# A change to a kernel

A Trainium2 kernel in raw Bass. Each change is traced through the code before it is run; then its result is given, and at the end why.

## The inputs

From the reference program:

~~~python
kernel_name = 'mk_audio_tower_d4_tok_audfeat512_r4_7ce488'
~~~

The reference program's inputs, by name, type and shape:

~~~text
x: float32 [4, 750, 128]
L0_tok_weight: float32 [128, 384]
L0_tok_bias: float32 [128]
L0_attn_expand: float32 [128, 544]
L0_attn_project: float32 [256, 128]
L0_attn_position_bias_mult: float32 []
L0_ffn_gfc1_w: float32 [128, 128]
L0_ffn_gfc1_b: float32 [128]
L0_ffn_gfc2_w: float32 [8, 128]
L0_ffn_gfc2_b: float32 [8]
L0_ffn_W1: float32 [512, 128]
L0_ffn_b1: float32 [512]
L0_ffn_W2: float32 [128, 512]
L0_ffn_b2: float32 [128]
L0_ffn_ln_g: float32 [128]
L0_ffn_ln_b: float32 [128]
L0_ffn_tv_W1: float32 [8, 512, 128]
L0_ffn_tv_b1: float32 [8, 512]
L0_ffn_tv_W2: float32 [8, 128, 512]
L0_ffn_tv_b2: float32 [8, 128]
L0_ffn_tv_ln_g: float32 [8, 128]
L0_ffn_tv_ln_b: float32 [8, 128]
L1_attn_Wq: float32 [128, 128]
L1_attn_bq: float32 [128]
L1_attn_Wk: float32 [128, 128]
L1_attn_bk: float32 [128]
L1_attn_Wv: float32 [128, 128]
L1_attn_bv: float32 [128]
L1_attn_Wo: float32 [128, 128]
L1_attn_bo: float32 [128]
L1_ffn_gate_Wk: float32 [128, 128]
L1_ffn_gate_bk: float32 [128]
L1_ffn_expert_queries: float32 [8, 128]
L1_ffn_Wqkv: float32 [8, 384, 128]
L1_ffn_bqkv: float32 [8, 384]
L1_ffn_Wo: float32 [8, 128, 128]
L1_ffn_bo: float32 [8, 128]
L1_ffn_g1: float32 [8, 128]
L1_ffn_be1: float32 [8, 128]
L1_ffn_W1: float32 [8, 512, 128]
L1_ffn_bf1: float32 [8, 512]
L1_ffn_W2: float32 [8, 128, 512]
L1_ffn_bf2: float32 [8, 128]
L1_ffn_g2: float32 [8, 128]
L1_ffn_be2: float32 [8, 128]
L2_attn_Wq: float32 [128, 128]
L2_attn_Wk: float32 [128, 128]
L2_attn_Wv: float32 [128, 128]
L2_attn_W1: float32 [16, 256]
L2_attn_b1: float32 [16]
L2_attn_W2: float32 [1, 16]
L2_attn_b2: float32 [1]
L2_ffn_attn_w: float32 [128, 1]
L2_ffn_attn_b: float32 [1]
L2_ffn_gate_w: float32 [128, 8]
L2_ffn_gate_b: float32 [8]
L2_ffn_w1: float32 [8, 128, 512]
L2_ffn_b1: float32 [8, 512]
L2_ffn_w2: float32 [8, 512, 128]
L2_ffn_b2: float32 [8, 128]
L3_attn_Wq: float32 [1024, 128]
L3_attn_Wk: float32 [1024, 128]
L3_attn_Wv: float32 [1024, 128]
L3_attn_Wo: float32 [128, 1024]
L3_ffn_gate_w: float32 [128, 8]
L3_ffn_gate_b: float32 [8]
L3_ffn_w1: float32 [8, 128, 256]
L3_ffn_b1: float32 [8, 256]
L3_ffn_w2: float32 [8, 256, 128]
L3_ffn_b2: float32 [8, 128]
~~~

## The kernel

This version passes the check below. Parts that the changes do not touch are left out, as marked.

~~~python
from contextlib import ExitStack, contextmanager
from dataclasses import dataclass
import concourse.bass as bass
from concourse import mybir
F32 = mybir.dt.float32
BF16 = mybir.dt.bfloat16
ALU = mybir.AluOpType
ACT = mybir.ActivationFunctionType
X = mybir.AxisListType.X
XY = mybir.AxisListType.XY
B, T_IN, D = 4, 750, 128
CONTEXT = 3
T = T_IN - CONTEXT + 1
P = 128
NT = (T + P - 1) // P
TP = NT * P
H0 = 3 * P
HALVES = ((0, H0), (H0, T))
E = 8
# ... lines 20 to 22 left out
FT = F // P
F3 = 256
# ... lines 25 to 31 left out
WQ_BIAS, WQ_END = 384, 386
WR_O, WR_UP, WR_DOWN, WR_BIAS, WR_NORM, WR_END = 0, 128, 640, 1154, 1159, 1161
# ... lines 34 to 36 left out
W4_UP, W4_DOWN, W4_BIAS, W4_END = 0, 256, 512, 515
# ... lines 38 to 53 left out
    at, out = 0, {}
# ... lines 55 to 88 left out
        self.engine, self.per_turn, self.n, self.loops = engine, per_turn, {}, []
    def now(self, name):
        value = self.n.get(name, 0)
        for register, loop in self.loops:
            per = self.per_turn.get((self.engine, loop, name), 0)
            if per:
                value = register * per + value
        return value
    def take(self, name, count=1):
        self.n[name] = self.n.get(name, 0) + count
        return self.now(name)
    @contextmanager
    def loop(self, eng, name, turns, entered):
        before = dict(self.n)
# ... lines 103 to 168 left out
    half, rest = divmod(rest, HALF)
# ... lines 170 to 188 left out
    now, before, after, keys = e < RUN, e > 0, e + 1 < RUN, e + 2 < RUN
# ... lines 190 to 263 left out
TANH_SLOTS = 3
X_SLOT, Y_SLOT = 0, 1
def last_attention_entries():
    out = [("query", 0, None), ("value", 0, None)]
    for e in range(E):
        for u in (5, 3, 4, 0):
            out.append(("score", e, u))
        if e + 1 < E:
            out.append(("query", e + 1, None))
        out.append(("score", e, 1))
        if e + 1 < E:
            out.append(("value", e + 1, None))
        out.append(("score", e, 2))
# ... lines 277 to 285 left out
def slot_before(i):
    return max((j for j in range(i) if slot_of(LAST[j]) == slot_of(LAST[i])), default=None)
def last_attention_cost(i):
    tiles = [last_entry(i - lag)[2] for lag in (0, SPREAD_LAG, WEIGH_LAG)]
    fill, spread, weigh = (0 if u is None else u + 1 for u in tiles)
    more = {"query": 1.4, "value": 1.2}.get(last_entry(i)[0], 0.2)
# ... lines 292 to 297 stand in the diff
        steps += [(("add", u, q), 3.95) for u in range(NT) for q in range(4)]
        steps += [(("add", NT, q), cost) for q, cost in enumerate((3.0, 1.5, 1.5, 4.0))]
        steps += norm_steps("h", *([(("fuse", EARLY), 12.0)] if b == 0 else []))
        return steps + [(("pool", 0), 3.0), (("pool", 1), 4.0), (("pool", 2), 1.5),
                        (("gate", 0), 3.0), (("gate", 1), 3.5)]
    if part == 1:
        steps = []
        for e in range(E):
            steps += [(("up2", e, i), 1.35) for i in range(FT)] + [(("down2", e, i), 2.6) for i in range(2)]
        steps.append((("back2",), 3.0))
        return steps + norm_steps("h", *([(("fuse", LATE), 12.0)] if b == 0 else []))
    if part == 2:
        return [(("last", i), last_attention_cost(i)) for i in range(len(LAST) + WEIGH_LAG)]
    steps = norm_steps("h") + [(("logits",), 1.2)]
    for e in range(E + 1):
        for half in range(2):
# ... lines 314 to 324 stand in the diff
    for b, part in parts:
        steps, done = tail_steps(b, part), 0.0
        whole = sum(cost for _, cost in steps)
        for step, cost in steps:
            out.append(((done + cost / 2) / whole, b, part, step))
            done += cost
    return [(b, part, step) for _, b, part, step in sorted(out, key=lambda entry: entry[0])]
# ... lines 332 to 338 left out
class TailLane:
# ... lines 340 to 343 left out
    xT: object
    QT: object
# ... lines 346 to 361 left out
    gates: object
# ... lines 363 to 365 left out
def audio_tower(nc, A, per_turn):
    with ExitStack() as ctx:
        def sb(name, shape, dt=F32):
            return ctx.enter_context(nc.sbuf_tensor(name, shape, dt))
        S = {name: ctx.enter_context(nc.semaphore(name)) for name in SEMAPHORES}
        ps = ctx.enter_context(nc.psum_tensor("ps", [P, 8, 512], F32))
# ... lines 372 to 379 left out
        xT = sb("xT", [P, TP + CONTEXT - 1])
# ... lines 381 to 387 left out
        QT = sb("QT", [P, 2, TP])
# ... lines 389 to 431 left out
        gates = sb("gates", [P, 8, B * NT])
# ... lines 433 to 469 left out
        fourth_w = shared[:, 0:E * W4_END].rearrange("p (e n) -> p e n", e=E)
# ... lines 471 to 478 left out
        ident, ones = C("ident"), C("ones")
# ... lines 480 to 483 left out
        def tile_of(ap, t):
            return ap[:, t * P:(t + 1) * P]
        def flat(ap):
            return ap[:, :, :].rearrange("p t d -> p (t d)")
# ... lines 488 to 500 left out
        def small(k):
            if k == 0:
                return dict(spread=spread[:, :], hqb=hqb[:, :], top=top[:, :], neg_top=neg_top[:, :],
                            total=total[:, :], rtotal=rtotal[:, :], gating=(lg, lg2, ex, pick, cand, m1[:, 0:NT]),
                            gates=gates[:, :, 0:NT], gcol=gcol[:, :])
            at = 5 * G
            return dict(spread=wr[:, 0:P], hqb=wr[:, P:P + TP // 8], top=wrow[:, at:at + 2],
# ... lines 508 to 510 left out
                        gates=gates[:, :, NT:2 * NT], gcol=wrow[:, at + 20:at + 20 + NT])
# ... lines 512 to 514 left out
        tails = (
# ... lines 516 to 518 left out
            TailLane(1, h=tokens(piece(k_room, 0)), hn=tokens(piece(k_room, 1)), xn=tokens(piece(k_room, 2)),
                     xT=piece(k_room, 3), QT=(piece(q_room, 1), piece(q_room, 2)),
# ... lines 521 to 525 left out
        def planes4(lane, e, f):
            return (flat(lane.V[0]), flat(lane.V[1]), lane.probs[0], lane.probs[1])[2 * (e % 2) + f]
        def slot_banks(entry):
            return (2, 3) if slot_of(entry) == Y_SLOT else (0, 2)
        def slot_ap(entry, keys):
            first, end = slot_banks(entry)
# ... lines 532 to 548 left out
        def _(sp):
# ... lines 550 to 568 left out
            def load_x(b):
                lane = lanes[b % LANES]
                sp.wait_ge(S["x_free"], n.take("x_free"))
                sp.dma_start(lane.xT[:, 0:T_IN], A["xT"][b, :, :]).then_inc(S[f"x_loaded{lane.k}"], 16)
            def spill(first):
                for b in range(first, first + LANES):
                    sp.wait_ge(S["h_ready"], n.take("h_ready"))
                    sp.dma_start(saved["h"][b, :, :], flat(lanes[b % LANES].h)).then_inc(S["h_spilled"], 16)
                    if b + LANES < B:
                        load_x(b + LANES)
                for b in range(first, first + LANES):
                    sp.wait_ge(S["front_done"], n.take("front_done"))
                    sp.dma_start(saved["xn"][b, :, :], flat(lanes[b % LANES].xn)).then_inc(S["front_spilled"], 16)
                    sp.dma_start(saved["xT"][b, :, :], lanes[b % LANES].xT_).then_inc(S["front_spilled"], 16)
# ... lines 583 to 585 left out
            def spill_merged(b):
                sp.wait_ge(S["merged"], n.take("merged"))
                sp.dma_start(saved["h"][b, :, :], flat(h)).then_inc(S["merged_spilled"], 16)
                sp.wait_ge(S["merged_spilled"], n.take("merged_spilled", 16))
            def load_hn(b):
                sp.dma_start(flat(tails[b % 2].hn), saved["h"][b, :, :]).then_inc(S[f"hn_loaded_{b % 2}"], 16)
# ... lines 592 to 599 left out
            def experts():
                for e in range(-1, RUN + 1):
# ... lines 602 to 605 left out
                    for what, *at in expert_steps(e):
                        n.take("ring_done", ENTRIES.get(what, 0))
                        if what == "values" and at[1] == 1:
# ... lines 609 to 614 left out
                            if first_of_stage(x + 1):
                                sp.dma_start(xT_, saved["xT"][batch_of(x + 1), :, :]).then_inc(S["xt_loaded"], 16)
                            if first_of_stage(e - 1):
                                spill_merged(batch_of(e - 2))
                                sp.dma_start(flat(h), saved["h"][batch_of(e - 1), :, :]).then_inc(S["h_loaded"], 16)
# ... lines 620 to 626 left out
                        elif what == "merge" and at[1] == 0 and e < RUN:
                            sp.wait_ge(S["wr_free"], n.take("wr_free"))
                            load_wr(e)
                            if first_of_stage(e):
                                sp.wait_ge(S["base_ready"], n.now("base_ready"))
                                sp.dma_start(flat(xn), saved["xn"][batch_of(e), :, :]).then_inc(S["base_loaded"], 16)
# ... lines 633 to 661 left out
            sp.dma_start(fourth_w, A["l4"].rearrange("e p n -> p e n")).then_inc(S["fourth_loaded"], 16)
# ... lines 663 to 672 left out
        def _(pool):
# ... lines 674 to 695 left out
            def affine(buf, scale, bias, done):
# ... lines 697 to 699 left out
                pool.drain().then_inc(S[done], 1)
# ... lines 701 to 746 left out
        def _(pe):
# ... lines 748 to 762 left out
            def feat(blocks, rhs, wait=True):
                base = n.now("feat_done")
                i = 0
                for w in blocks:
                    m = w.shape[1]
                    for lo, hi in HALVES:
                        if i >= 4:
                            pe.wait_ge(S["feat_done"], base + (i - 3))
                        pe.matmul(ps[0:m, i % 4, 0:hi - lo], w, rhs[:, lo:hi], start=True, stop=True)\
                            .then_inc(S["feat_ready"], 1)
                        i += 1
                n.take("feat_done", i)
                if wait:
                    pe.wait_ge(S["feat_done"], n.now("feat_done"))
            def tok(tiles, products, done, width=D):
                base = n.now(done)
                for t in range(tiles):
                    if t >= 4:
                        pe.wait_ge(S[done], base + (t - 3))
# ... lines 782 to 785 left out
                pe.wait_ge(S[done], n.take(done, tiles))
# ... lines 787 to 830 left out
            def fuse(heads):
                base, at = n.now("fuse_done"), {}
                for i, (what, e) in enumerate(fuse_steps(heads)):
                    w, out = third_w[:, e, :], ps[:, i % 4, :]
                    at[what, e] = i
                    if i >= 4:
                        pe.wait_ge(S["fuse_done"], base + (i - 3))
# ... lines 838 to 840 left out
                    else:
                        pe.wait_ge(S["fuse_done"], base + (at["turned", e] + 1))
# ... lines 843 to 848 left out
            def experts():
# ... lines 850 to 858 left out
                def pair():
# ... lines 860 to 863 left out
                    first = 2 + 2 * ((turns["pair"] - 1) % 2)
# ... lines 865 to 916 left out
                def turned(src, ready, key):
                    pe.wait_ge(S[ready], n.take(ready))
# ... lines 919 to 1015 left out
            def front(lane):
                x_loaded, operand_ready = f"x_loaded{lane.k}", f"operand_ready{lane.k}"
                xT_ = lane.xT_
                def operand():
                    pe.wait_ge(S[operand_ready], n.take(operand_ready))
# ... lines 1021 to 1077 left out
            def tail():
                base = {}
                def operand(k):
                    pe.wait_ge(S[f"operand_ready_{k}"], n.take(f"operand_ready_{k}"))
# ... lines 1082 to 1090 left out
                def done(k, count):
                    if count > 0:
                        pe.wait_ge(S[f"feat_done_{k}"], base[k] + count)
                def mixed(lane, k, part):
# ... lines 1095 to 1098 left out
                    for i in range(4 * part, 4 * part + 4):
                        done(k, i - 2)
                        out = ps[:, 5 + i % 3, :]
                        if i < 6:
                            lo, hi = HALVES[i % 2]
                            pe.matmul(out[:, 0:hi - lo], C(("hq2", "hk2", "q2")[i // 2]), lane.xT[:, lo:hi],
                                      start=True, stop=True).then_inc(S[f"feat_ready_{k}"], 1)
                        else:
# ... lines 1107 to 1109 left out
                            mm.then_inc(S[f"tok_ready_{k}"], 1)
# ... lines 1111 to 1138 left out
                def add(lane, k, u, q):
                    if u == 0:
                        if q == 1:
                            done(k, 6)
                            pe.wait_ge(S[f"tok_done_{k}"], n.take(f"tok_done_{k}", 2))
# ... lines 1144 to 1166 left out
                def pool(lane, k, i):
                    if i == 0:
                        x_copied(k)
                        pe.wait_ge(S[f"heads_done_{k}"], n.take(f"heads_done_{k}"))
                        for half, (lo, hi) in enumerate(HALVES):
                            pe.matmul(ps[:, 5 + half, 0:hi - lo], pool_w[:, :], lane.xT[:, lo:hi], start=True, stop=True)\
                                .then_inc(S[f"feat_ready_{k}"], 1)
                        n.take(f"feat_done_{k}", 2)
                    elif i == 2:
                        operand(k)
                        pe.matmul(ps[:, 7, 0:8], lane.spread, C("gate_w2"), start=True, stop=True)\
                            .then_inc(S[f"tok_ready_{k}"], 1)
                def job(k, i, bank, terms, half):
                    lo, hi = HALVES[half]
                    for c, (w, rhs) in enumerate(terms):
                        mm = pe.matmul(ps[:, bank, 0:hi - lo], w, rhs[:, lo:hi], start=(c == 0),
                                       stop=(c == len(terms) - 1))
                    mm.then_inc(S[f"feat_ready_{k}"], 1)
                def second(lane, k, what, e, i):
                    w, first = wts[:, e % 2, :], 2 * (FT + 1) * e
                    if e == 0 and what == "up2" and i == 0:
                        pe.wait_ge(S[f"feat_done_{k}"], n.now(f"feat_done_{k}"))
                        pe.wait_ge(S[f"tok_done_{k}"], n.take(f"tok_done_{k}"))
# ... lines 1190 to 1204 left out
                def back2(k):
                    operand(k)
                    for half in range(2):
                        for t in range(3):
                            mm = pe.transpose(ps[:, 5 + half, t * P:(t + 1) * P], tile_of(sum2, 3 * half + t), ident)
                        mm.then_inc(S[f"tok_ready_{k}"], 1)
                    n.take(f"tok_done_{k}", 2)
                def last(lane, k, i):
                    if i == 0:
                        x_copied(k)
                        pe.wait_ge(S[f"tok_done_{1 - k}"], n.now(f"tok_done_{1 - k}"))
                        pe.wait_ge(S[f"feat_done_{1 - k}"], n.now(f"feat_done_{1 - k}"))
                        base["slot", k] = n.now(f"slot_done_{k}")
                    def slot_done(entry):
                        pe.wait_ge(S[f"slot_done_{k}"], base["slot", k] + entry + 1)
                    at = i - SPREAD_LAG
                    turned_tiles = last_entry(at)[2] + 1 if last_entry(at)[0] == "score" else 0
                    def spread(half):
                        for j in range(3 * half, min(3 * half + 3, turned_tiles)):
                            mm = pe.transpose(ps[:, SPREAD_BANK, (j % 3) * P:(j % 3 + 1) * P],
                                              last_probs(lane, at)[:, j * P:(j + 1) * P], ident)
# ... lines 1226 to 1249 left out
                    first = slot_banks(entry)[0]
                    if what == "query":
                        for half, (lo, hi) in enumerate(HALVES):
                            mm = pe.matmul(ps[:, first + half, 0:hi - lo], fused[:, e, 0:P], lane.xT[:, lo:hi],
                                           start=True, stop=True)
                    elif what == "value":
                        for t in range(NT):
                            mm = pe.matmul(ps[:, first + t // 3, t % 3 * P:(t % 3 + 1) * P], tile_of(lane.xT, t),
                                           fused[:, e, P:2 * P], start=True, stop=True)
                    elif what == "score":
# ... lines 1260 to 1262 left out
                        for a in range(keys // width):
                            pe.matmul(ps[:, first + a, 0:width], tile_of(lane.QT[e % 2], u),
                                      lane.xT[:, a * width:(a + 1) * width], start=True, stop=False,
# ... lines 1266 to 1268 left out
                        mm = pe.matmul(ps[:, first + keys // width - 1, lo:hi], identb[:, :], maskb[:, 2 * P:2 * P + left],
# ... lines 1270 to 1273 left out
                    if i == len(LAST) + WEIGH_LAG - 1:
                        n.take(f"heads_done_{k}")
                def logits(lane, k):
                    x_copied(k)
                    for t in range(NT):
# ... lines 1279 to 1308 stand in the diff
                        turn(lane, k, 0 if part == 3 else 5)
                    elif what == "mixed":
                        mixed(lane, k, *at)
                    elif what == "add":
                        add(lane, k, *at)
                    elif what == "pool":
# ... lines 1315 to 1322 left out
                        second(lane, k, what, *at)
                    elif what == "back2":
                        back2(k)
                    elif what == "last":
                        last(lane, k, *at)
                    elif what == "logits":
# ... lines 1329 to 1336 stand in the diff
            n = Tally("scalar", per_turn)
            def turned(dst):
                act.wait_ge(S["turned1"], n.take("turned1"))
                act.activation(dst[:, H0:T], ps[:, 5, 0:T - H0], ACT.Copy).then_inc(S["copied1"], 1)
            def turned_x(lane):
                for half, (lo, hi) in enumerate(HALVES):
                    act.wait_ge(S["xn_turned"], n.take("xn_turned"))
                    act.activation(lane.xT_[:, lo:hi], ps[:, 4 + half, 0:hi - lo], ACT.Copy)\
                        .then_inc(S["xn_copied"], 1)
            def feat(blocks, half_sum=half_sum):
                i = 0
                for func, dst, opts in blocks:
                    for half, (lo, hi) in enumerate(HALVES):
                        act.wait_ge(S["feat_ready"], n.take("feat_ready"))
                        more = {"accum_out": half_sum[:, half:half + 1]} if "sums" in opts else {}
                        for out in [dst] + opts.get("also", []):
                            last = act.activation(out[:, lo:hi], ps[0:dst.shape[0], i % 4, 0:hi - lo], func,
                                                  bias=opts.get("bias", 0.0), scale=opts.get("scale", 1.0), **more)
                        last.then_inc(S["feat_done"], 1)
                        i += 1
# ... lines 1357 to 1359 left out
            def values(dst, tiles=NT):
                for t in range(tiles):
                    act.wait_ge(S["tok_ready"], n.take("tok_ready"))
                    act.activation(dst[:, t, :], ps[:, 4 + t % 4, 0:D], ACT.Copy).then_inc(S["tok_done_a"], 1)
            def attention(spec):
                def exponentials(u):
# ... lines 1366 to 1369 left out
                    act.activation(dst, src, ACT.Exp, bias=neg_top[:, u % 2:u % 2 + 1],
                                   scale=1.0 if spec.mask else spec.scale,
                                   accum_out=total[:, u % 4:u % 4 + 1]).then_inc(S["probs_ready"], 1)
                def copy_half(u):
                    tiles = len(key_tiles(spec.keys(u)))
                    if tiles > 3:
                        act.wait_ge(S["turned1"], n.take("turned1"))
                        act.activation(flat(probsT[:, 3:tiles, :]), ps[:, 5, 0:(tiles - 3) * P], ACT.Copy)\
# ... lines 1378 to 1387 left out
            def fuse(heads):
                for i, (what, e) in enumerate(fuse_steps(heads)):
                    act.wait_ge(S["fuse_ready"], n.take("fuse_ready"))
                    dst = natural[:, e % 2, :] if what == "turned" else fused[:, e, :]
                    act.activation(dst, ps[:, i % 4, 0:dst.shape[1]], ACT.Copy).then_inc(S["fuse_done"], 1)
            def experts():
# ... lines 1394 to 1417 left out
                def lifts(half):
                    lo, hi = HALVES[half]
                    act.wait_ge(S["group_ready"], n.take("group_ready"))
                    act.activation(lift[:, lo:hi], ps[:, 6, 0:hi - lo], ACT.Copy).then_inc(S["lifted"], 1)
                def keys(x, i):
# ... lines 1423 to 1426 left out
                    bias = wq[:, WQ_BIAS + i // 2:WQ_BIAS + i // 2 + 1]
# ... lines 1428 to 1443 left out
                for e in range(-1, RUN + 1):
                    for what, *at in expert_steps(e):
# ... lines 1446 to 1457 left out
                        elif what == "turn_x1":
                            halves(attT, ACT.Identity, scale=wr[:, WR_NORM:WR_NORM + 1],
                                   bias=wr[:, WR_NORM + 1:WR_NORM + 2])
# ... lines 1461 to 1468 left out
            act.activation(C("rel"), C("rel"), ACT.Sigmoid, bias=R("mult")).then_inc(S["decay_ready"], 1)
            def front(lane):
                act.wait_ge(S["lane_free"], n.take("lane_free"))
                for t in range(NT):
                    act.wait_ge(S["tok_ready"], n.take("tok_ready"))
                    act.activation(lane.h[:, t, :], ps[:, 4 + t % 4, 0:D], ACT.Relu).then_inc(S["tok_done_a"], 1)
# ... lines 1475 to 1479 left out
                for t in range(NT):
                    act.wait_ge(S["tok_ready"], n.take("tok_ready"))
                    act.activation(lane.y[:, t, :], ps[:, 4 + t % 4, P:2 * P], ACT.Gelu)
                    act.activation(V[:, t, :], ps[:, 4 + t % 4, 0:P], ACT.Copy).then_inc(S["tok_done_a"], 1)
# ... lines 1484 to 1492 left out
                act.activation(lane.merged[:, 0:F], ps[:, 5 + lane.k, :], ACT.Copy).then_inc(S["first_merged"], 1)
# ... lines 1494 to 1511 left out
            def tail():
                used = {}
                def feat(k, dst, src, func, **more):
                    act.wait_ge(S[f"feat_ready_{k}"], n.take(f"feat_ready_{k}"))
                    act.activation(dst, src, func, **more).then_inc(S[f"feat_done_{k}"], 1)
# ... lines 1517 to 1520 left out
                def mixed(lane, k, part):
                    for i in range(4 * part, min(4 * part + 4, 6)):
# ... lines 1523 to 1528 left out
                        else:
                            feat(k, lane.QT[0][:, lo:hi], src, ACT.Copy, scale=float(D) ** -0.5)
                def exponentials(lane, k):
                    act.wait_ge(S[f"max_ready_{k}"], n.take(f"max_ready_{k}"))
                    act.activation(cut(lane.probs[0][:, 0:T], T), ps[:, 5:7, 0:T // 2], ACT.Exp, bias=lane.neg_top[:, 0:1],
                                   accum_out=lane.total[:, 0:1]).then_inc(S[f"probs_ready_{k}"], 1)
                def add(lane, k, u, q):
# ... lines 1536 to 1544 left out
                    for i, (g, _) in enumerate(quad):
                        if q == 1 and u and i == 2:
                            exponentials(lane, k)
                        last = act.activation(tanh_buffers[4 * (s % TANH_SLOTS) + i][:, 0:T], lane.QT[1][:, 0:T], ACT.Tanh,
                                              bias=lane.hqb[:, u * (P // 8) + g:u * (P // 8) + g + 1])
                    if quad:
                        last.then_inc(S["hidden_ready"], 1)
                    elif q == 1:
                        exponentials(lane, k)
                def pool(lane, k, i):
                    if i == 0:
                        for half, (lo, hi) in enumerate(HALVES):
                            feat(k, hid[:, 0, lo:hi], ps[:, 5 + half, 0:hi - lo], ACT.Copy)
                    elif i == 1:
                        act.wait_ge(S[f"logits_ready_{k}"], n.take(f"logits_ready_{k}"))
                        act.activation(hid[:, 1, 0:T], hid[:, 0, 0:T], ACT.Exp, bias=lane.pooled[:, 1:2],
# ... lines 1561 to 1566 left out
                def second(k, what, e, i):
                    first, bias = 2 * (FT + 1) * e, wts[:, e % 2, W2_BIAS:W2_END]
                    if what == "up2":
                        for at in (2 * i, 2 * i + 1):
                            half, f = divmod(at, FT)
                            lo, hi = HALVES[half]
                            feat(k, hid[:, f, lo:hi], ps[:, 4 + (first + at) % 4, 0:hi - lo], ACT.Gelu,
                                 bias=bias[:, f:f + 1])
                    else:
                        lo, hi = HALVES[i]
                        feat(k, outs2[e % 2][:, lo:hi], ps[:, 4 + (first + 2 * FT + i) % 4, 0:hi - lo], ACT.Gelu,
                             bias=bias[:, FT:FT + 1])
                def last(lane, k, i):
                    what, e, u = last_entry(i - SPREAD_LAG)
                    if what == "score" and u >= 3:
                        act.wait_ge(S[f"spread1_{k}"], n.take(f"spread1_{k}"))
                        act.activation(flat(last_probsT(lane, i - SPREAD_LAG)[:, 3:u + 1, :]), ps[:, SPREAD_BANK, 0:(u - 2) * P], ACT.Copy)\
# ... lines 1584 to 1588 left out
                    first = slot_banks(entry)[0]
                    if what == "score":
# ... lines 1591 to 1593 left out
                        act.activation(cut(last_probs(lane, i)[:, 0:keys], keys), slot_ap(entry, keys), ACT.Exp,
                                       bias=lane.neg_top[:, at:at + 1], scale=float(D) ** -0.5,
                                       accum_out=lane.total[:, unit % 4:unit % 4 + 1]).then_inc(S[f"slot_done_{k}"], 1)
                        return
                    act.wait_ge(S[f"slot_ready_{k}"], n.now(f"slot_ready_{k}"))
                    if what == "query":
                        for half, (lo, hi) in enumerate(HALVES):
                            copy = act.activation(lane.QT[e % 2][:, lo:hi], ps[:, first + half, 0:hi - lo], ACT.Copy)
                    else:
# ... lines 1603 to 1618 stand in the diff
                    if what == "turn":
                        turn(lane, k, 0 if part == 3 else 5)
                    elif what == "mixed":
                        mixed(lane, k, *at)
                    elif what == "add":
                        add(lane, k, *at)
                    elif what == "pool":
                        pool(lane, k, *at)
                    elif what == "gate" and at[0] == 0:
                        gate(lane, k, 1 if part == 0 else NT)
                    elif what == "fuse":
                        fuse(at[0])
                    elif what in ("up2", "down2"):
                        second(k, what, *at)
                    elif what == "back2":
# ... lines 1634 to 1641 stand in the diff
            n = Tally("vector", per_turn)
            def over(ap, tiles, width):
                return ap.unsqueeze(1).to_broadcast([P, tiles, width])
            def ready():
                v.drain().then_inc(S["operand_ready"], 1)
            def norm_parts(src, dst, measured=False, lane=lanes[0]):
# ... lines 1648 to 1669 left out
            def turned(dst):
                v.wait_ge(S["turned0"], n.take("turned0"))
                v.tensor_copy(dst[:, 0:H0], ps[:, 4, 0:H0]).then_inc(S["copied0"], 1)
            def tok(tiles, use, done=True):
# ... lines 1674 to 1684 left out
            def attention(spec, dst):
# ... lines 1686 to 1698 left out
                def copy_half(u):
                    tiles = min(3, len(key_tiles(spec.keys(u))))
                    v.wait_ge(S["turned0"], n.take("turned0"))
                    v.tensor_copy(flat(probsT[:, 0:tiles, :]), ps[:, 4, 0:tiles * P]).then_inc(S["copied0"], 1)
# ... lines 1703 to 1760 left out
            def experts():
                turns = {"pair": 0}
                def entry():
                    v.wait_ge(S["peak_ready"], n.take("peak_ready"))
                    turns["pair"] += 1
                    first = 2 + 2 * ((turns["pair"] - 1) % 2)
# ... lines 1767 to 1779 left out
                def divide(g):
# ... lines 1781 to 1786 left out
                    for a in range(2):
                        last = v.tensor_tensor(
# ... lines 1789 to 1793 left out
                    last.then_inc(S["peak_done"], 1)
                    if g == 1:
                        v.drain().then_inc(S["att_ready"], 1)
                def add_product(base):
                    v.wait_ge(S[base], n.take(base))
                    src = entry()
                    halves = [flat(buf).rearrange("p (a n) -> p a n", a=2) for buf in (y, x1)]
                    v.tensor_tensor(halves[0], src[:, :, 0:H0], halves[1], ALU.add).then_inc(S["peak_done"], 1)
                    v.drain()
                def merge(x, i):
# ... lines 1804 to 1811 left out
                    if i == 2:
                        last = v.drain()
                        if x % E == E - 1:
                            last.then_inc(S["merged"], 1)
# ... lines 1816 to 1874 left out
            for i, name in enumerate(("hq2", "hk2", "q2")):
                last = v.tensor_copy(C(name), ps[:, 1, i * P:(i + 1) * P])
            last.then_inc(S["fold_done"], 1)
            def front(lane, b):
                h, xn, x1, y, merged, g8, pooled, half_sum = (lane.h, lane.xn, lane.x1, lane.y, lane.merged, lane.g8,
                                                              lane.pooled, lane.half_sum)
                def ready():
                    v.drain().then_inc(S[f"operand_ready{lane.k}"], 1)
# ... lines 1883 to 1973 left out
            def tail():
                gating = {}
                def ready(k, name="operand_ready"):
                    v.drain().then_inc(S[f"{name}_{k}"], 1)
# ... lines 1978 to 1991 left out
                def turn(lane, k, bank):
                    v.wait_ge(S[f"turned0_{k}"], n.take(f"turned0_{k}"))
                    v.tensor_copy(lane.xT[:, 0:H0], ps[:, bank, 0:H0]).then_inc(S[f"copied0_{k}"], 1)
# ... lines 1995 to 1997 left out
                def mixed(lane, k, part):
                    if part == 0:
                        pairs = flat(lane.probsT).rearrange("p (g j) -> p g j", j=8)
                        parts_of = lane.probs[0].rearrange("p (g j) -> p g j", j=8)
                        for half, (lo, hi) in enumerate(((0, P // 8), (P // 8, TP // 8))):
                            v.wait_ge(S[f"feat_done_{k}"], n.take(f"feat_done_{k}"))
# ... lines 2004 to 2010 left out
                    for i in (6, 7):
                        v.wait_ge(S[f"tok_ready_{k}"], n.take(f"tok_ready_{k}"))
                        some = slice(3 * (i - 6), 3 * (i - 6) + 3)
                        v.tensor_copy(flat(lane.V[0][:, some, :]), ps[:, 5 + i % 3, 0:H0]).then_inc(S[f"tok_done_{k}"], 1)
# ... lines 2015 to 2048 left out
                def pool(lane, k, i):
                    pooled = lane.pooled
                    if i == 0:
                        v.wait_ge(S[f"feat_done_{k}"], n.take(f"feat_done_{k}", 2))
# ... lines 2053 to 2058 left out
                    elif i == 1:
                        v.wait_ge(S[f"exps_ready_{k}"], n.take(f"exps_ready_{k}"))
                        v.tensor_tensor(hid[:, 2, 0:T], hid[:, 1, 0:T], lane.xT[:, 0:T], ALU.mult)
# ... lines 2062 to 2068 left out
                        ready(k)
                    else:
                        v.wait_ge(S[f"tok_ready_{k}"], n.take(f"tok_ready_{k}"))
                        v.tensor_tensor(lane.gating[0][:, 0, :], ps[:, 7, 0:8], R("gate_b2"), ALU.add)\
                            .then_inc(S[f"tok_done_{k}"], 1)
                        v.drain()
                def gate(lane, k, part, i):
                    if i == 0:
                        gating[k] = gating_parts(1 if part == 0 else NT, part == 0, *lane.gating, lane.gates, f"_{k}")
                    next(gating[k])
                def merge2(lane, k, e):
                    column(lane, e, 1)
                    v.wait_ge(S[f"feat_done_{k}"], n.take(f"feat_done_{k}", 2 * (FT + 1)))
# ... lines 2082 to 2087 left out
                def back2(lane, k):
                    merge2(lane, k, E - 1)
                    ready(k)
                    for half in range(2):
                        v.wait_ge(S[f"tok_ready_{k}"], n.take(f"tok_ready_{k}"))
                        some = slice(3 * half, 3 * half + 3)
                        v.tensor_tensor(flat(lane.h[:, some, :]), ps[:, 5 + half, 0:H0], flat(lane.h[:, some, :]), ALU.add)\
                            .then_inc(S[f"tok_done_{k}"], 1)
                    v.drain()
                def last(lane, k, i):
                    what, e, u = last_entry(i - SPREAD_LAG)
                    if what == "score":
                        tiles = min(3, u + 1)
                        v.wait_ge(S[f"spread0_{k}"], n.take(f"spread0_{k}"))
                        v.tensor_copy(flat(last_probsT(lane, i - SPREAD_LAG)[:, 0:tiles, :]),
# ... lines 2103 to 2120 left out
                        v.tensor_scalar(lane.neg_top[:, at:at + 1], lane.top[:, at:at + 1], -float(D) ** -0.5, None,
                                        ALU.mult).then_inc(S[f"max_ready_{k}"], 1)
                    if i == len(LAST) + WEIGH_LAG - 1:
                        v.drain()
                def logits(lane, k):
                    v.wait_ge(S[f"tok_ready_{k}"], n.take(f"tok_ready_{k}"))
# ... lines 2127 to 2139 stand in the diff
                        v.drain()
                v.sem_inc(S["shared_free"], 1)
                for buf in (tails[1].xT, *tails[1].QT, *tails[1].probs):
                    v.memset(buf[:, T:TP], 0.0)
                for b, part, (what, *at) in TAIL:
                    lane, k = tails[b % 2], b % 2
# ... lines 2146 to 2153 left out
                    elif what == "turn":
                        turn(lane, k, 0 if part == 3 else 5)
                    elif what == "mixed":
                        mixed(lane, k, *at)
                    elif what == "add":
                        add(b, lane, k, *at)
                    elif what == "pool":
# ... lines 2161 to 2166 stand in the diff
                        back2(lane, k)
                    elif what == "last":
# ... lines 2169 to 2178 stand in the diff
    import numpy as np
    f32 = np.float32
    def down(w, tiles):
        return w.T.reshape(tiles, P, -1).transpose(1, 0, 2).reshape(P, -1)
    def columns(b, tiles):
        return b.reshape(tiles, P).T
# ... lines 2185 to 2196 left out
    const = {
        "ident": np.eye(P, dtype=f32), "ones": np.ones((P, P), f32),
# ... lines 2199 to 2234 left out
    for e in range(E):
        wq, wk, wv = a["L1_ffn_Wqkv"][e].reshape(3, D, D)
        bq, bk, bv = a["L1_ffn_bqkv"][e].reshape(3, D)
        l1.append(np.concatenate([places_first(wq).T, places_first(wk).T, wv.T,
# ... lines 2239 to 2241 left out
        l1r.append(np.concatenate([bv, a["L1_ffn_bo"][e], a["L1_ffn_g1"][e], a["L1_ffn_be1"][e],
                                   a["L1_ffn_g2"][e], a["L1_ffn_be2"][e]]))
    out = {
# ... lines 2245 to 2249 left out
        "xT": a["x"].transpose(0, 2, 1),
# ... lines 2251 to 2273 left out
~~~

## The check

Each version is built for the chip and then run in the instruction-level simulator with its race detector on. The run must end, and the outputs must be finite and agree with the reference within bounds. A version can fail by a data race, a semaphore race, a deadlock, NaN or inf, wrong values, a read of memory that it has not written, or a refusal by the build. The simulator fills memory that was never written with NaN and refuses most reads of bytes that still belong to an earlier tile.

## Change 1, to the kernel above

~~~diff
--- before.py
+++ after.py
@@ -292,6 +292,7 @@
     return more + 0.22 * fill + 0.16 * spread + 0.25 * weigh
 def norm_steps(source, *between):
     return [(("measure", source), 2.5), *between, (("normalise", source), 3.5), (("turn",), 1.5)]
+BIAS_AT = 4
 def tail_steps(b, part):
     if part == 0:
         steps = norm_steps("hn") + [(("mixed", i), 3.0) for i in range(2)]
@@ -314,11 +315,11 @@
             if e < E:
                 steps.append((("up4", e, half), 1.35))
             if e:
-                steps.append((("back4", e - 1, half), 0.8))
+                steps.append((("down4", e - 1, half), 1.2))
             if e == 0:
                 steps.append((("gate", half), 0.2))
-        if e < E:
-            steps += [(("down4", e, half), 1.3) for half in range(2)]
+            if e == BIAS_AT:
+                steps.append((("bias", half), 0.8))
     return steps + [(("final",), 0.5)]
 def woven(*parts):
     out = []
@@ -1279,30 +1280,53 @@
                         pe.matmul(ps[:, 3, 8 * t:8 * t + 8], onerow, row(R("gate_b3")), start=True, stop=False)
                         mm = pe.matmul(ps[:, 3, 8 * t:8 * t + 8], tile_of(lane.xT, t), C("gate_w3"), start=False, stop=True)
                     mm.then_inc(S[f"tok_ready_{k}"], 1)
+                    n.take(f"tok_done_{k}")
                     base[k] = n.now(f"feat_done_{k}")
-                    n.take(f"feat_done_{k}", 6 * E)
+                    n.take(f"feat_done_{k}", 4 * E)
                 def fourth(lane, k, what, e, half):
-                    w, first, tiles = fourth_w[:, e, :], 6 * e, F3 // P
+                    w, first, tiles = fourth_w[:, e, :], 4 * e, F3 // P
                     if what == "up4":
                         if lane.k == 0 and n.now("fourth_loaded") == 0:
                             pe.wait_ge(S["fourth_loaded"], n.take("fourth_loaded", 16))
                         for f in range(tiles):
                             at = first + 2 * half + f
-                            done(k, at - 2)
-                            job(k, at, at % 3, [(w[:, W4_UP + f * P:W4_UP + (f + 1) * P], lane.xT)], half)
+                            done(k, at - 1)
+                            job(k, at, at % 2, [(w[:, W4_UP + f * P:W4_UP + (f + 1) * P], lane.xT)], half)
                     else:
-                        at = first + 4 + half
-                        done(k, max(first + 2 * (half + 1), at - 2))
-                        job(k, at, at % 3, [(w[:, W4_DOWN + f * P:W4_DOWN + (f + 1) * P], planes4(lane, e, f))
-                                            for f in range(tiles)], half)
-                def back4(lane, k, e, half):
-                    pe.wait_ge(S[f"tok_done_{k}"], n.take(f"tok_done_{k}"))
-                    done(k, 6 * e + 4 + half + 1)
-                    for t in range(3):
-                        mm = pe.transpose(ps[:, 3, t * P:(t + 1) * P], tile_of(lane.QT[e % 2], 3 * half + t), ident)
-                    mm.then_inc(S[f"tok_ready_{k}"], 1)
-                    if (e, half) == (E - 1, 1):
+                        done(k, first + 2 * (half + 1))
+                        out = tokens_bank(k, half)
+                        for i in range(3):
+                            t = 3 * half + i
+                            for f in range(tiles):
+                                mm = pe.matmul(out[:, i * P:(i + 1) * P], tile_of(planes4(lane, e, f), t),
+                                               w[:, W4_DOWN + f * P:W4_DOWN + (f + 1) * P],
+                                               start=(f == 0), stop=(f == tiles - 1))
+                        mm.then_inc(S[f"tok_ready_{k}"], 1)
+                def tokens_bank(k, half):
+                    if n.now(f"tok_done_{k}") > 1:
+                        pe.wait_ge(S[f"tok_done_{k}"], n.now(f"tok_done_{k}") - 1)
+                    n.take(f"tok_done_{k}")
+                    return ps[:, 2 + half, :]
+                def bias(lane, k, i):
+                    if i == 0:
+                        operand(k)
+                        pe.wait_ge(S[f"tok_done_{k}"], n.now(f"tok_done_{k}"))
+                        for half in range(2):
+                            for t in range(3):
+                                mm = pe.transpose(ps[0:E, 2 + half, t * P:(t + 1) * P], lane.gates[:, :, 3 * half + t], ident)
+                            if half == 0:
+                                mm = pe.transpose(ps[0:E, 2, 3 * P:4 * P], fourth_w[:, :, W4_END - 1], ident)
+                            mm.then_inc(S[f"feat_ready_{k}"], 1)
+                        base[k] += 2
+                        n.take(f"feat_done_{k}", 2)
+                        return
+                    done(k, 4 * (BIAS_AT + 1) - 2)
+                    for half in range(2):
                         n.take(f"tok_done_{k}")
+                        for t in range(3):
+                            mm = pe.matmul(ps[:, 2 + half, t * P:(t + 1) * P], tile_of(lane.QT[half][0:E], t),
+                                           lane.QT[0][0:E, 3 * P:4 * P], start=True, stop=True)
+                        mm.then_inc(S[f"tok_ready_{k}"], 1)
                 for b, part, (what, *at) in TAIL:
                     lane, k = tails[b % 2], b % 2
                     if what == "turn":
@@ -1329,8 +1353,8 @@
                         logits(lane, k)
                     elif what in ("up4", "down4"):
                         fourth(lane, k, what, *at)
-                    elif what == "back4":
-                        back4(lane, k, *at)
+                    elif what == "bias":
+                        bias(lane, k, *at)
             tail()
         @block.scalar
         def _(act):
@@ -1603,16 +1627,12 @@
                         copy = act.activation(flat(lane.V[e % 2]).rearrange("p (a n) -> p a n", a=2),
                                               ps[:, first:first + 2, 0:H0], ACT.Copy)
                     copy.then_inc(S[f"slot_done_{k}"], 1)
-                def fourth(lane, k, what, e, half):
+                def fourth(lane, k, e, half):
                     lo, hi = HALVES[half]
                     tiles, bias = F3 // P, fourth_w[:, e, W4_BIAS:W4_END]
-                    if what == "up4":
-                        for f in range(tiles):
-                            feat(k, planes4(lane, e, f)[:, lo:hi], ps[:, (6 * e + 2 * half + f) % 3, 0:hi - lo], ACT.Relu,
-                                 bias=bias[:, f:f + 1])
-                    else:
-                        feat(k, lane.QT[e % 2][:, lo:hi], ps[:, (6 * e + 4 + half) % 3, 0:hi - lo], ACT.Identity,
-                             bias=bias[:, tiles:tiles + 1])
+                    for f in range(tiles):
+                        feat(k, planes4(lane, e, f)[:, lo:hi], ps[:, (4 * e + 2 * half + f) % 2, 0:hi - lo], ACT.Relu,
+                             bias=bias[:, f:f + 1])
                 load_exp()
                 for b, part, (what, *at) in TAIL:
                     lane, k = tails[b % 2], b % 2
@@ -1634,8 +1654,11 @@
                         load_exp()
                     elif what == "last":
                         last(lane, k, *at)
-                    elif what in ("up4", "down4"):
-                        fourth(lane, k, what, *at)
+                    elif what == "up4":
+                        fourth(lane, k, *at)
+                    elif what == "bias" and at[0] == 0:
+                        feat(k, lane.QT[0][0:E, 0:4 * P], ps[0:E, 2, 0:4 * P], ACT.Copy)
+                        feat(k, lane.QT[1][0:E, 0:3 * P], ps[0:E, 3, 0:3 * P], ACT.Copy)
             tail()
         @block.vector
         def _(v):
@@ -2127,13 +2150,13 @@
                     v.tensor_copy(lane.gating[0][:, :, :], ps[:, 3, 0:8 * NT].rearrange("p (t e) -> p t e", e=8))\
                         .then_inc(S[f"tok_done_{k}"], 1)
                     v.drain()
-                def back4(lane, k, e, half):
+                def down4(lane, k, e, half):
                     if half == 0:
                         column(lane, e, NT)
                     v.wait_ge(S[f"tok_ready_{k}"], n.take(f"tok_ready_{k}"))
                     for i in range(3):
                         t = 3 * half + i
-                        last = v.scalar_tensor_tensor(lane.h[:, t, :], ps[:, 3, i * P:(i + 1) * P],
+                        last = v.scalar_tensor_tensor(lane.h[:, t, :], ps[:, 2 + half, i * P:(i + 1) * P],
                                                       lane.gcol[:, t:t + 1], lane.h[:, t, :], ALU.mult, ALU.add)
                     last.then_inc(S[f"tok_done_{k}"], 1)
                     if half:
@@ -2161,6 +2184,8 @@
                         pool(lane, k, *at)
                     elif what == "gate":
                         gate(lane, k, part, *at)
+                        if part == 3 and at[0] == 1:
+                            ready(k)
                     elif what == "up2" and at[0] and at[1] == 1:
                         merge2(lane, k, at[0] - 1)
                     elif what == "back2":
@@ -2169,10 +2194,17 @@
                         last(lane, k, *at)
                     elif what == "logits":
                         logits(lane, k)
-                    elif what == "back4":
-                        back4(lane, k, *at)
+                    elif what == "down4":
+                        down4(lane, k, *at)
+                    elif what == "bias" and at[0] == 1:
+                        for half in range(2):
+                            v.wait_ge(S[f"tok_ready_{k}"], n.take(f"tok_ready_{k}"))
+                            some = slice(3 * half, 3 * half + 3)
+                            v.tensor_tensor(flat(lane.h[:, some, :]), ps[:, 2 + half, 0:H0], flat(lane.h[:, some, :]),
+                                            ALU.add).then_inc(S[f"tok_done_{k}"], 1)
+                        v.drain()
                     elif what == "final":
-                        n.take(f"feat_done_{k}", 6 * E)
+                        n.take(f"feat_done_{k}", 4 * E + 2)
                         v.drain().then_inc(S[f"h_final_{k}"], 1)
             tail()
 def _layout(a):
~~~

### Trace

**Step 1, the hunks in order.**
1. `BIAS_AT = 4`; part 3 steps now run `up4`, then `("down4", e-1, half)`, then `gate`, and at e = 4 `("bias", half)`.
2. PE: `logits` takes `tok_done_k` once and reserves `4 * E` of `feat_done_k`. `fourth` uses banks 0 and 1 for up, and banks 2 and 3, token-major, for down. New `tokens_bank` and `bias`.
3. PE dispatch: `bias` replaces `back4`.
4. ACT: `fourth` handles up only, on banks `% 2`.
5. ACT dispatch: `bias` 0 copies PSUM partitions 0:8 to `QT[0][0:E, 0:512]` and `QT[1][0:E, 0:384]`.
6. DVE: `down4` reads bank `2 + half`; `ready(k)` follows gate 1 in part 3; `bias` 1 adds into `lane.h`; `final` takes `4 * E + 2`.

**Step 2, step order.** For e = 0: up4(0,0), gate 0, up4(0,1), gate 1. For e = 1: up4(1,0), down4(0,0), up4(1,1), down4(0,1). For e = 4: up4(4,0), down4(3,0), bias 0, up4(4,1), down4(3,1), bias 1. For e = 8: down4(7,0), down4(7,1). PE, ACT and DVE walk the same TAIL.

**Step 3, `feat_done` numbering on PE.** `base[k] = n.now(...)`, then 32 are reserved. Jobs 4e+2half+f increment `feat_ready` once each, and ACT's `feat` answers each once. Before bias 0 the jobs issued are 0..17 (e = 0..3 gives 16, up4(4,0) gives 2). Bias 0 increments `feat_ready` twice and ACT answers with two feats. Then `base[k] += 2`. For job 18, `done(k, 17)` waits for old base + 19: jobs 0..16 plus two bias feats are 19 increments, but ACT is in order, so count 19 means jobs 0..17 and the first bias feat. Job 16, the last user of bank 0, is therefore read. Job 19: `done(k, 18)` means all 18 jobs and both bias copies, so job 17's bank 1 is free. Job 0: `done(k,-1)` is skipped by `count > 0`; job 1: `done(k, 0)` is skipped too; job 2: `done(k,1)` means job 0 is read.

**Step 4, do jobs 0 and 1 start on free banks 0 and 1?** Part 3's turn writes bank 0 and the next one; `x_copied(k)` in `logits` precedes both. Before the change banks 0, 1 and 2 were used in the same place with the same skipped waits. Bank 3 is the logits bank. Bank 2 is first written by down4(0,0), after `done(k, 2)`; its earlier user was up4 job 2. Who used bank 2 before that? The part 2 slot (2,3) of this lane. The turn follows `h` being complete through the weigh phase, whose entries need every slot read, and `x_copied` follows the turn. Bank 2 is free.

**Step 5, can the other lane use banks 0 to 3 at that time?** Parts 0 and 1 use banks 4 to 7; `last` begins with waits on `tok_done_{1-k}` and `feat_done_{1-k}` using `n.now`. With 4E+2 in feat, `n.now` counts 32 + 2 if bias ran. Every part 3 step precedes unless woven with part 2; both use low banks, so they cannot be woven. The woven part is 0 or 1, per `turn(lane, k, 0 if part == 3 else 5)`.

**Step 6, `tok_done` on PE.** Let T0 be `n.now` before logits. What values does DVE produce? Logits copy: +1. down4: 16. bias 1: 2. Total 19. PE takes: logits 1, tokens_bank 16, bias i=1 2. Total 19, matching. Formerly `back4` waited after `take`, with a final take: 1 + 16, matching too. At the first tokens_bank, n.now = T0+1. `n.now > 1` guards only a negative or trivial wait; wait for T0: earlier drains. Half 0 writes bank 2, which the logits did not use, so T0 suffices. Take gives T0+2. down4(0,1): wait T0+1, the logits copy done, bank 3 free. down4(1,0): now T0+3, wait T0+2: down4(0,0) read. Correct for alternation.

**Step 7, bias 0 between down4(3,0) and down4(3,1).** Takes so far: 1 + 7 = 8, so `n.now` = T0+8 and the wait is for T0+8: down4(3,0) has been read. Banks 2 and 3 are free. Does DVE reach that without PE's later work? Yes, down4(3,0) needs only its own `tok_ready`. Then transposes fill banks 2 and 3, ACT copies them. Next down4(3,1) writes bank 3: `tokens_bank` waits `tok_done` T0+7, which does not cover ACT's copy of bank 3. However `up4(4,1)` comes between: job 19 waited `done(k, 18)`, which with the raised base is old base + 20, both bias feats. Bank 3 is free of ACT's read. down4(3,1) also waits `done(k, 4*3+4=16)`. Safe on bank 3.

**Step 8, bias 1.** `done(k, 18)`: both copies landed in `QT`. Banks 2 and 3 are then written without a `tok_done` wait inside. Bank 2: last DVE read was down4(3,0), covered at T0+8. ACT's copy of bank 2 is covered. Bank 3: down4(3,1) was just issued by PE, and DVE's `scalar_tensor_tensor` reads bank 3 after it. Bias 1 comes immediately after down4(3,1) in TAIL for this lane. The code is `done(k, 4 * (BIAS_AT + 1) - 2)`, then `for half in range(2): n.take(f"tok_done_{k}")` and matmuls into `ps[:, 2 + half, ...]`. The take alone is no wait. So at half = 1, is there an order between DVE's down4(3,1) read of bank 3 and the PE write? `done` concerns ACT alone. ACT's count of 18 does not depend on DVE's down4(3,1). Does any wait cover it? The last PE wait on `tok_done` was T0+7 in down4(3,1) itself, after T0+8 in bias 0; down4(3,1) raises the DVE count to T0+9, which no one waits for before bank 3 is overwritten.

**Step 9, is step 8 escaped by an intervening wait?** Between down4(3,1) and bias 1, TAIL may weave steps of the other lane, but those wait on lane 1-k semaphores; shared DVE progress could order it by chance, through such waits. The woven order is by fractions. Batches are 4, and the final batch's part 3 probably has no partner, though the `parts` list lines are left out. With no partner, PE goes down4(3,1) matmuls, bias half 0 (three small matmuls, K = 8), then bias half 1 into bank 3. DVE reads bank 3 with three `scalar_tensor_tensor` instructions only after `tok_ready` from down4(3,1). Three 128-column matmuls for half 0 take far less than DVE's three reads, so PE overwrites bank 3 mid-read: unordered, and also a bank conflict under the PSUM page of the Trainium skill, which reports an error for a TensorE write and VectorE read on one bank and quadrant.

**Step 10, recheck of the TAIL order.** The diff shows, within the half loop: up4, down4(e-1, half), gate if e == 0, then `if e == BIAS_AT: steps.append(("bias", half))`. So down4(3,1) precedes bias 1 directly; the finding stands. down4(4,0) afterwards waits `n.now - 1`: takes are 1+8+2 = 11, wait T0+10, the bias half 0 add. Right.

**Step 11, operands of the bias path.** `lane.gates[:, :, 3*half+t]` is [128, 8], strided, and transposed to 8 partitions at `ps[0:E]`. `fourth_w[:, :, W4_END - 1]` is the down bias column, [128, 8], to columns 384:512, giving bias rows by expert. The result is gates.T.T @ bias, the sum over e of g·b. Correct values. `gates` is written by DVE before `ready(k)` at gate 1; PE `operand(k)` at bias 0 takes it. Are other `operand_ready_k` users between them? None in part 3. ACT writes `QT[0][0:8, 0:512]`, columns under TP = 768; QT tiles are no longer used by fourth. The earlier readers, the scores of `last`, are complete.

**Step 12, planes.** planes4 for e uses V[0], V[1] or the probs by parity; up4(e+2) rewrites planes while down4(e) reads them. up4(2,0) follows down4(0,1) on PE, and ACT writes after `feat_ready` of job 8, issued after the down matmuls; in-order matmul completion on PE closes it. Token tile 5 uses columns 640:768, where T = 748; columns 748:768 of probs are zeroed by `v.memset(buf[:, T:TP], 0.0)` for lane 1, and V is written in full by NT tiles. Lane 0's lines are left out.

**Step 13, weighing.** Values, counts and banks 0 to 2 close. The unguarded access is bias half 1 writing bank 3 while DVE still reads down4(3,1). No printed wait closes it, at least for a batch whose part 3 has no woven partner. No deadlock precedes it, since counts agree. Forecast: a data race on PSUM bank 3.

Verdict before the run: it fails with a data race (chance of passing: 8 in 100).

### Result

The version failed with a data race.

~~~text
PsumBankConflict: PSUM bank conflict (core 0): DVE READ(ps) and the earlier PE WRITE(ps) both use PSUM bank 3, partitions 0-31, and nothing orders them: the earlier instruction is PE instruction #14034 and engine DVE is only synchronized with PE instructions through #14024.
Prior Instruction I-23383 :  PE Matmult out=[dt.float32@ps_set+1792:[[4096, 128], [1, 128]]] in=[dt.float32@QT_set+384:[[1536, 8], [1, 128]], dt.float32@QT_set+1024:[[1536, 8], [1, 128]]] start_tensor_calc=True stop_tensor_calc=True tile_size=(32, 128) tile_position=(0, 0)  update:S[tok_ready_0]++1
Current Instruction I-47962 : DVE TensorScalarPtr wait:S[tok_ready_0]>=14 out=[dt.float32@h_set+384:[[768, 128], [1, 128]]] in=[dt.float32@ps_set+1536:[[4096, 128], [1, 128]], dt.float32@gcol_set+3:[[6, 128], [1, 1]], dt.float32@h_set+384:[[768, 128], [1, 128]]] op0=AluOpType.mult reverse0=False op1=AluOpType.add reverse1=False apply_transpose=False is_tensor_scalar_addr=False is_scalar_tensor_tensor=True is_tensor_tensor_scan=False negate_second_output=False 
~~~

## Trying a fix

Step 8 found this: I-23383 is the last bias 1 matmul into bank 3, and I-47962, waiting for `tok_ready_0` >= 14, is `down4(3, 1)` starting its bank 3 reads. The repair is the `tok_done` wait that `tokens_bank` already supplies per half.

~~~diff
--- before.py
+++ after.py
@@ -1323,7 +1323,7 @@
                     done(k, 4 * (BIAS_AT + 1) - 2)
                     for half in range(2):
-                        n.take(f"tok_done_{k}")
+                        out = tokens_bank(k, half)
                         for t in range(3):
-                            mm = pe.matmul(ps[:, 2 + half, t * P:(t + 1) * P], tile_of(lane.QT[half][0:E], t),
+                            mm = pe.matmul(out[:, t * P:(t + 1) * P], tile_of(lane.QT[half][0:E], t),
                                            lane.QT[0][0:E, 3 * P:4 * P], start=True, stop=True)
                         mm.then_inc(S[f"tok_ready_{k}"], 1)
~~~

With T0 as in step 6, half 0 now waits for T0+8 and half 1 for T0+9, which is `down4(3, 1)` read out of bank 3. The count taken stays one per half, so later waits keep their values. The vector engine reaches T0+9 without any bias product, so no deadlock follows. Left-out lines, such as lane 0's padding, could still hide another fault, but the printed counts agree. Chance of passing: 88 in 100.

The patched version passed the check.

The pass confirms that the wait in `tokens_bank` orders the overwrite of bank 3. The patched version was not run on a chip. It cures the fault: half 0's wait for T0+8 repeats bias 0's, and half 1's for T0+9 is the missing one. What it gives up is the overlap of half 1's matmuls with the vector engine's reads of `down4(3, 1)`, which was the fault.

## Why change 1 failed

The rule is that a TensorE write and a VectorE read of one PSUM bank and quadrant need an order. It comes from the message and from the Trainium skill's PSUM page, which makes such an overlap a hardware error in which the read mostly gets wrong data. Before the change each `back4` waited on `tok_done` before refilling bank 3. On a chip the failing version would be exposed whenever the two overlap, and would read the bias product where that write lands first (not run).

The trace in hindsight. The forecast of the race was right. Step 8 decided it, and its counts T0+7, T0+8 and T0+9 recount correctly.

Step 4 is false in "its earlier user was up4 job 2": in the changed code job 2 goes to bank 2 % 2 = 0, and up jobs use banks 0 and 1 alone. Its finding that bank 2 is free leans on the slots of `last`.

Step 9 supposed that the final batch matters, but the message names lane 0, while the last of four batches is lane 1. Its timing comparison had no figures, and its "PE overwrites bank 3 mid-read" does not match the reported pair, in which the last matmul of half 1 is the earlier access and the first read of tile 3 the current one. The result settles the doubt over an order gained by chance through woven steps: for that pair there was none.

Step 5 is false in "Parts 0 and 1 use banks 4 to 7": for batch 0 `tail_steps` puts a `fuse` step in each of these parts, and `fuse` writes `ps[:, i % 4, :]`, banks 0 to 3. Its weaving argument and step 11's statement that the earlier `QT` readers are complete rested on left-out lines.

To carry over. When a step is inserted between producers that alternate over two PSUM banks, list the last reader of each bank and find the wait that covers it. A tally `take` without a `wait_ge` orders nothing, and a wait on one reader engine's semaphore says nothing about the other engine's reads unless the signalling engine had itself waited for them.
